# Second residual, norm and router phase rescheduled from two tiles per round to one tile per round beside the shared-expert rounds

A Trainium2 kernel in raw Bass, reviewed for correctness before it was run.

## The reference

~~~python
import numpy as np
import jax
import jax.numpy as jnp
def _softmax(x, axis=-1):
    return jax.nn.softmax(x, axis=axis)
def _gelu(x):
    return jax.nn.gelu(x, approximate=True)
def _silu(x):
    return jax.nn.silu(x)
def _sigmoid(x):
    return jax.nn.sigmoid(x)
def _layernorm(x, axis=-1, eps=1e-05):
    m = jnp.mean(x, axis=axis, keepdims=True)
    v = jnp.var(x, axis=axis, keepdims=True)
    return (x - m) / jnp.sqrt(v + eps)
def _scatter_add(tgt, idx, src, axis=0):
    return tgt.at[idx].add(src)
def _segment_sum(src, seg, n):
    return jax.ops.segment_sum(src, seg, n)
kernel_name = 'mk_decoder_preln_d1_seqx_r4_79a0c9'
def setup_inputs(seed: int=0):
    np.random.seed(seed)
    _w = jnp.asarray
    def _rec_inputs():
        import jax
        import jax.numpy as jnp
        _rk = jax.random.key(seed)
        x = -0.000125 + 0.9999 * jax.random.normal(jax.random.fold_in(_rk, 1), (4, 512, 512), jnp.float32)
        _lenS = 512 - jax.random.randint(jax.random.fold_in(_rk, 7), (4,), 0, max(1, 512 // 4) + 1, jnp.int32)
        _lenS2 = 512 - jax.random.randint(jax.random.fold_in(_rk, 8), (4,), 0, max(1, 512 // 4) + 1, jnp.int32)
        itok_BxS_13_99985 = jax.random.randint(jax.random.fold_in(_rk, 11), (4, 512), 13, 99986, jnp.int32)
        _ctx_2048P = jax.random.normal(jax.random.fold_in(_rk, 12), (4, 16, 512), jnp.float32)
        _ctx_2048c = jax.random.dirichlet(jax.random.fold_in(_rk, 512), 0.3 * jnp.ones((16,), jnp.float32), (4, 512))
        _ctx_2048t = jnp.einsum('bsk,bkd->bsd', _ctx_2048c, _ctx_2048P)
        _ctx_2048t = _ctx_2048t * jax.lax.rsqrt(jnp.mean(jnp.square(_ctx_2048t)) + 1e-12) * 0.953939
        ctx_2048 = 6.82029e-06 + 0.0200006 * (_ctx_2048t + 0.3 * jax.random.normal(jax.random.fold_in(_rk, 612), (4, 512, 512), jnp.float32))
        return (x, itok_BxS_13_99985, ctx_2048)
    x, itok_BxS_13_99985, ctx_2048 = _rec_inputs()
    def _L0_attn_setup():
        import jax, jax.numpy as jnp
        import numpy as np
        EPS_NORM = 1e-06
        EPS_Q = 1e-05
        def rmsnorm(x, g):
            var = jnp.mean(jnp.square(x), axis=-1, keepdims=True)
            return x * jax.lax.rsqrt(var + EPS_NORM) * g
        def act_quant(x):
            scale = 127.0 / jnp.clip(jnp.max(jnp.abs(x), axis=-1, keepdims=True), EPS_Q, None)
            return jnp.clip(jnp.round(x * scale), -128.0, 127.0) / scale
        def weight_quant(w):
            scale = 1.0 / jnp.clip(jnp.mean(jnp.abs(w)), EPS_Q, None)
            return jnp.clip(jnp.round(w * scale), -1.0, 1.0) / scale
        def ste(x, fn):
            return x + jax.lax.stop_gradient(fn(x) - x)
        def bitlinear(x, w, g):
            xn = rmsnorm(x, g)
            xq = ste(xn, act_quant)
            wq = ste(w, weight_quant)
            return jnp.einsum('bsd,od->bso', xq, wq)
        key = jax.random.key(seed)
        k1, k2, k3 = jax.random.split(key, 3)
        B, S, D, I = (4, 1024, 512, 1408)
        x = jax.random.normal(k1, (B, S, D), dtype=jnp.float32)
        w_gate = jax.random.normal(k2, (2 * I, D), dtype=jnp.float32) * D ** (-0.5)
        g_gate = jnp.ones((D,), dtype=jnp.float32)
        w_down = jax.random.normal(k3, (D, I), dtype=jnp.float32) * I ** (-0.5)
        g_down = jnp.ones((I,), dtype=jnp.float32)
        return {'x': x, 'w_gate': w_gate, 'g_gate': g_gate, 'w_down': w_down, 'g_down': g_down}
    _L0_attn_all = _L0_attn_setup()
    _L0_attn_in = {k: v for k, v in _L0_attn_all.items() if k in ('w_gate', 'g_gate', 'w_down', 'g_down')}
    del _L0_attn_all
    def _L0_xattn_setup():
        import jax, jax.numpy as jnp
        import numpy as np
        B, S, D = (4, 1024, 512)
        E = 4
        F = 2048 // E
        VOCAB = 25000
        key = jax.random.key(seed)
        k1, k2, k3, k4, k5 = jax.random.split(key, 5)
        hidden_states = jax.random.normal(k1, (B, S, D), dtype=jnp.float32)
        token_ids = jax.random.randint(k2, (B, S), 0, VOCAB, dtype=jnp.int64)
        Wg = jax.random.normal(k3, (E, F, D), dtype=jnp.float32) * 0.02
        Wu = jax.random.normal(k4, (E, F, D), dtype=jnp.float32) * 0.02
        Wd = jax.random.normal(k5, (E, D, F), dtype=jnp.float32) * 0.02
        return {'hidden_states': hidden_states, 'token_ids': token_ids, 'Wg': Wg, 'Wu': Wu, 'Wd': Wd}
    _L0_xattn_all = _L0_xattn_setup()
    _L0_xattn_in = {k: v for k, v in _L0_xattn_all.items() if k in ()}
    del _L0_xattn_all
    def _L0_ffn_setup():
        import jax, jax.numpy as jnp
        import numpy as np
        H = 512
        I = 352
        E = 8
        TOP_K = 2
        N_SHARED = 2
        IS = N_SHARED * I
        key = jax.random.key(seed)
        ks = jax.random.split(key, 8)
        s_h = 1.0 / np.sqrt(H)
        s_i = 1.0 / np.sqrt(I)
        s_is = 1.0 / np.sqrt(IS)
        return {'hidden_states': jax.random.normal(ks[0], (1, 512, H), jnp.float32), 'gate_w': jax.random.normal(ks[1], (E, H), jnp.float32) * s_h, 'w_gate': jax.random.normal(ks[2], (E, H, I), jnp.float32) * s_h, 'w_up': jax.random.normal(ks[3], (E, H, I), jnp.float32) * s_h, 'w_down': jax.random.normal(ks[4], (E, I, H), jnp.float32) * s_i, 'sw_gate': jax.random.normal(ks[5], (H, IS), jnp.float32) * s_h, 'sw_up': jax.random.normal(ks[6], (H, IS), jnp.float32) * s_h, 'sw_down': jax.random.normal(ks[7], (IS, H), jnp.float32) * s_is}
    _L0_ffn_all = _L0_ffn_setup()
    _L0_ffn_in = {k: v for k, v in _L0_ffn_all.items() if k in ('gate_w', 'w_gate', 'w_up', 'w_down', 'sw_gate', 'sw_up', 'sw_down')}
    del _L0_ffn_all
    return {'x': x, 'itok_BxS_13_99985': itok_BxS_13_99985, 'ctx_2048': ctx_2048, 'L0_attn_w_gate': _L0_attn_in['w_gate'], 'L0_attn_g_gate': _L0_attn_in['g_gate'], 'L0_attn_w_down': _L0_attn_in['w_down'], 'L0_attn_g_down': _L0_attn_in['g_down'], 'L0_ffn_gate_w': _L0_ffn_in['gate_w'], 'L0_ffn_w_gate': _L0_ffn_in['w_gate'], 'L0_ffn_w_up': _L0_ffn_in['w_up'], 'L0_ffn_w_down': _L0_ffn_in['w_down'], 'L0_ffn_sw_gate': _L0_ffn_in['sw_gate'], 'L0_ffn_sw_up': _L0_ffn_in['sw_up'], 'L0_ffn_sw_down': _L0_ffn_in['sw_down']}
def reference(x, itok_BxS_13_99985, ctx_2048, L0_attn_w_gate, L0_attn_g_gate, L0_attn_w_down, L0_attn_g_down, L0_ffn_gate_w, L0_ffn_w_gate, L0_ffn_w_up, L0_ffn_w_down, L0_ffn_sw_gate, L0_ffn_sw_up, L0_ffn_sw_down):
    import jax
    import jax.numpy as jnp
    def _L0_attn_ref(x, w_gate, g_gate, w_down, g_down):
        import jax, jax.numpy as jnp
        import numpy as np
        EPS_NORM = 1e-06
        EPS_Q = 1e-05
        def rmsnorm(x, g):
            var = jnp.mean(jnp.square(x), axis=-1, keepdims=True)
            return x * jax.lax.rsqrt(var + EPS_NORM) * g
        def act_quant(x):
            scale = 127.0 / jnp.clip(jnp.max(jnp.abs(x), axis=-1, keepdims=True), EPS_Q, None)
            return jnp.clip(jnp.round(x * scale), -128.0, 127.0) / scale
        def weight_quant(w):
            scale = 1.0 / jnp.clip(jnp.mean(jnp.abs(w)), EPS_Q, None)
            return jnp.clip(jnp.round(w * scale), -1.0, 1.0) / scale
        def ste(x, fn):
            return x + jax.lax.stop_gradient(fn(x) - x)
        def bitlinear(x, w, g):
            xn = rmsnorm(x, g)
            xq = ste(xn, act_quant)
            wq = ste(w, weight_quant)
            return jnp.einsum('bsd,od->bso', xq, wq)
        y = bitlinear(x, w_gate, g_gate)
        gate, v = jnp.split(y, 2, axis=-1)
        swiglu_out = gate * jax.nn.sigmoid(gate) * v
        z = bitlinear(swiglu_out, w_down, g_down)
        return z
    def _L0_xattn_ref(hidden_states, token_ids, Wg, Wu, Wd):
        import jax, jax.numpy as jnp
        import numpy as np
        B, S, D = (4, 1024, 512)
        E = 4
        F = 2048 // E
        VOCAB = 25000
        tokens_per_expert = VOCAB // E
        tid = jnp.clip(token_ids, 0, VOCAB - 1)
        expert_ids = jnp.minimum(tid // tokens_per_expert, E - 1)
        out = jnp.zeros_like(hidden_states)
        for e in range(E):
            g = jax.nn.silu(jnp.einsum('bsd,fd->bsf', hidden_states, Wg[e]))
            u = jnp.einsum('bsd,fd->bsf', hidden_states, Wu[e])
            y = jnp.einsum('bsf,df->bsd', g * u, Wd[e])
            out = jnp.where((expert_ids == e)[..., None], y, out)
        return out
    def _L0_ffn_ref(hidden_states, gate_w, w_gate, w_up, w_down, sw_gate, sw_up, sw_down):
        import jax, jax.numpy as jnp
        import numpy as np
        H = 512
        I = 352
        E = 8
        TOP_K = 2
        N_SHARED = 2
        IS = N_SHARED * I
        B, S, _ = hidden_states.shape
        x = hidden_states.reshape(-1, H)
        N = x.shape[0]
        logits = x @ gate_w.T
        scores = jax.nn.softmax(logits, axis=-1)
        topk_w, topk_i = jax.lax.top_k(scores, TOP_K)
        g = jnp.einsum('nh,ehi->eni', x, w_gate)
        u = jnp.einsum('nh,ehi->eni', x, w_up)
        h = jax.nn.silu(g) * u
        eo = jnp.einsum('eni,eih->enh', h, w_down)
        combine = jnp.zeros((N, E), x.dtype).at[jnp.arange(N)[:, None], topk_i].add(topk_w)
        y = jnp.einsum('ne,enh->nh', combine, eo)
        sh = jax.nn.silu(x @ sw_gate) * (x @ sw_up)
        y = y + sh @ sw_down
        return y.reshape(B, S, H)
    x = x + _L0_attn_ref(_layernorm(x, axis=-1), L0_attn_w_gate, L0_attn_g_gate, L0_attn_w_down, L0_attn_g_down)
    x = x + _L0_xattn_ref(_layernorm(x, axis=-1), itok_BxS_13_99985, ctx_2048, ctx_2048, ctx_2048)
    x = x + _L0_ffn_ref(_layernorm(x, axis=-1), L0_ffn_gate_w, L0_ffn_w_gate, L0_ffn_w_up, L0_ffn_w_down, L0_ffn_sw_gate, L0_ffn_sw_up, L0_ffn_sw_down)
    return x
_drawn_inputs = setup_inputs
def setup_inputs(seed=0):
    import zlib
    import numpy as np
    out = dict(_drawn_inputs(seed))
    spreads = {'L0_attn_g_gate': (1.0, 0.2), 'L0_attn_g_down': (1.0, 0.2)}
    factors = {}
    for name, (base, spread) in spreads.items():
        noise = np.random.default_rng([zlib.crc32(name.encode()), seed]).standard_normal(out[name].shape)
        drawn = base * np.exp(spread * noise) if base else spread * noise
        out[name] = jnp.asarray(drawn.astype(out[name].dtype))
    for name, factor in factors.items():
        out[name] = (out[name] * factor).astype(out[name].dtype)
    return out
~~~

## The kernel before

This version passed the check below.

Parts that the change does not touch are left out, as marked.

~~~python
from collections import namedtuple
from contextlib import ExitStack
import numpy as np
import concourse.bass as bass
import concourse.mybir as mybir
F32, F16, BF16 = mybir.dt.float32, mybir.dt.float16, mybir.dt.bfloat16
I32 = mybir.dt.int32
ALU = mybir.AluOpType
ACT = mybir.ActivationFunctionType
AX = mybir.AxisListType
P = 128
D = 512
KD = D // P
N = 2048
T = N // P
IA = 1408
KI = IA // P
CW = 352
HALVES = 2
CA = IA // CW
E_B, E_C = 4, 8
J_B = T + E_B - 1
J_C = 2 * T + E_C - 1
VOCAB = 25000
PER_EXPERT = VOCAB // E_B
IC = 352
ICP = 384
IS = 704
SHARES = IS // IC
SLOT = KD * 2 * IC + (ICP // P) * D
LOADS_PER_SLOT = 4
CHUNK = SLOT // LOADS_PER_SLOT
SLOTS = SHARES + E_C
CHUNKS = SLOTS * LOADS_PER_SLOT
assert SHARES == 2 and CHUNK * LOADS_PER_SLOT == SLOT
EPS_LN, EPS_RMS, EPS_Q = 1e-5, 1e-6, 1e-5
MAGIC = 12582912.0
SCALE_B, SCALE_C = 256.0, 64.0
R0 = 20
R1 = R0 + J_C
TILES = SHARES * T + J_C
PAIRS = T // 2
S_ROUNDS = PAIRS
SELS = 8
Step = namedtuple("Step", "t u h first")
def pipeline(engine, count, stages, begin=None, end=None, kind=None):
    todo = [(g, stage, *(span[0] if span else (0, count))) for g, stage, *span in stages]
    begin = min(g + lo for g, _, lo, _ in todo) if begin is None else begin
    end = max(g + hi for g, _, _, hi in todo) if end is None else end
    k_lo, k_hi = kind or (0, count)
    first = max(begin, max(g + max(lo, k_lo) + 2 for g, _, lo, _ in todo))
    turns = max(0, (min(end, min(g + min(hi, k_hi) for g, _, _, hi in todo)) - first) // 2)
    def straight(rounds):
        for r in rounds:
            for g, stage, lo, hi in todo:
                if lo <= r - g < hi:
                    stage(Step(r - g, (r - g) % 2, (r - g) // 2, r - g))
    if turns == 0:
        straight(range(begin, end))
        return
    straight(range(begin, first))
    with engine.Fori(0, turns) as i:
        for c in range(2):
            for g, stage, _, _ in todo:
                t = first + c - g
                stage(Step(i * 2 + t, t % 2, i + t // 2, t))
    straight(range(first + 2 * turns, end))
def routed(s):
    return R0 <= s.first < R1
def shared_part(s):
    k = s.first - (0 if s.first < R0 else J_C)
    return s.h + (k // SHARES - s.first // 2), k % SHARES
def results_before(s):
    if routed(s):
        return s.t - (R0 - R0 // SHARES)
    return shared_part(s)[0] + (0 if s.first < R0 else J_C)
def rows_slot(s):
    return s.u if routed(s) else (s.first - shared_part(s)[1]) % 2
def output_pair(s):
    k = s.first - (TILES - PAIRS)
    return s.t - (TILES - PAIRS), k % 2, s.h + (k // 2 - s.first // 2)
def of_pair(stage, i):
    return lambda s: stage(Step(s.t * 2 + i, i, s.t, s.first * 2 + i))
def before(engine, sem, t, back, per=1):
    if isinstance(t, int) and t < back:
        return
    engine.wait_ge(sem, (t - (back - 1)) * per)
def build(nc, x, tok, wgate, wdown, ggate, gdown, ctxt, gatew, wmoe, out):
    ctx = ExitStack()
    with ctx:
        def sb(name, shape, dt):
            return ctx.enter_context(nc.sbuf_tensor(name, shape, dt))
        def sem(name):
            return ctx.enter_context(nc.semaphore(name))
        def two(name):
            return [sem(f"{name}{i}") for i in range(2)]
        def dram(name, shape, dt):
            return nc.dram_tensor(name, shape, dt, kind="Internal").ap()
# ... lines 99 to 105 left out
        class Carver:
            def __init__(self, tensor, slot, slots):
                self.flat, self.at, self.end = tensor, slot * SLOT, (slot + slots) * SLOT
            def take(self, n, dt):
                words = n * (2 if dt == F32 else 1)
                view = self.flat[:, self.at:self.at + words]
                self.at += words
                assert self.at <= self.end
                return view if dt == F16 else view.bitcast(dt)
        stage_hi, stage_lo = Carver(w_hi, 0, 4), Carver(w_lo, 0, 4)
        OG = 2 * IA
# ... lines 117 to 212 left out
        banks = ctx.enter_context(nc.psum_tensor("banks", [P, 8, 512], F32))
# ... lines 214 to 248 left out
        s_x2, s_st, s_mo, s_rs, s_small = sem("s_x2"), sem("s_st"), sem("s_mo"), sem("s_rs"), sem("s_small")
        s_h, s_hi, s_lo, s_x2out, s_hout = sem("s_h"), sem("s_hi"), sem("s_lo"), two("s_x2out"), two("s_hout")
        s_T, s_ev, s_lg, s_lgev = sem("s_T"), sem("s_ev"), sem("s_lg"), sem("s_lgev")
        pad_done = sem("pad_done")
        exp_done = sem("exp_done")
        c_idx, c_shared, c_rows, c_T, c_ev = sem("c_idx"), two("c_shared"), two("c_rows"), sem("c_T"), sem("c_ev")
        c_gu, c_sil, c_p, c_pT = sem("c_gu"), sem("c_sil"), sem("c_p"), sem("c_pT")
        c_hi_s, c_lo_s, c_dn, c_yev, c_out = sem("c_phi"), sem("c_plo"), sem("c_dn"), sem("c_yev"), two("c_out")
# ... lines 257 to 259 left out
        CTX = 2 * D
        CTX_CHUNKS = E_B * KD * D // CTX
        ctx_span = (0, CTX_CHUNKS)
        CTX_LAG = T + 3 - CTX_CHUNKS
        HALF = T // 2
        def tiles(ap, t):
            return ap[bass.ds(t * P, P), :]
        def alone(engine, name, s, value):
            engine.wait_ge(s, value)
            engine.sem_inc(passed[name], 1)
        def slot_9_free(engine):
            engine.wait_ge(s_lg, T)
            engine.wait_ge(s_hi, T)
            engine.wait_ge(s_lo, T)
            for u in range(2):
                engine.wait_ge(s_hout[u], 16 * HALF)
                engine.wait_ge(s_x2out[u], 16 * HALF)
        last = (TILES - PAIRS, TILES)
        W_B = J_B // 2 * 2
        W_REST = CHUNKS - W_B
        W_FREE = W_REST - LOADS_PER_SLOT
        W_LAG = -6
        pairs = (0, PAIRS)
        assert W_LAG + W_FREE >= S_ROUNDS and W_LAG + W_REST <= R0
        block = ctx.enter_context(nc.Block())
        @block.sync
        def _(sp):
            sp.dma_start(tokI[:], tok[:]).then_inc(tok_in, 16)
            sp.dma_start(gg, ggate.broadcast_to([P, D])).then_inc(gains_in, 16)
            sp.dma_start(gw32[:], gatew[:]).then_inc(gains_in, 16)
            for k in range(KD):
                sp.dma_start(wg32[k], wgate[:, k * OG:(k + 1) * OG]).then_inc(wg_in[k], 16)
                if k < 2:
                    sp.dma_start(xin[k], tiles(x, k)).then_inc(x_in[k], 16)
            sp.dma_start(wd32, wdown[:]).then_inc(wd_in, 16)
            def load_x(s):
                if isinstance(s.t, int) and s.t < 2:
                    return
# ... lines 298 to 315 left out
            stages = [(3, store_x1), (1, load_res), (CTX_LAG - 1, load_ctx, ctx_span), (3, store_hb), (-5, load_x)]
            pipeline(sp, T, stages, end=-2)
            sp.wait_ge(tern_done, KD)
            sp.dma_start(gd, gdown.broadcast_to([P, IA])).then_inc(gd_in, 16)
# ... lines 320 to 331 left out
            pipeline(sp, J_B, [(-1, b_load, (0, W_B)), (1, b_store)])
            def s_load(s):
                before(sp, s_x2out[s.u], s.h, 1, 16)
                before(sp, s_h, s.t, 2)
                sp.dma_start(xS[s.u], tiles(x1_d, s.t)).then_inc(s_x[s.u], 16)
            def s_storex2(s):
                sp.wait_ge(s_x2, s.t + 1)
                sp.dma_start(tiles(x2_d, s.t), xS[s.u]).then_inc(s_x2out[s.u], 16)
            def s_storeh(s):
                sp.wait_ge(s_hi, s.t + 1)
                sp.wait_ge(s_lo, s.t + 1)
                sp.dma_start(tiles(hC_d, s.t), rowsS[s.u]).then_inc(s_hout[s.u], 16)
            def s_stored(s):
                alone(sp, "sp", s_hout[s.u], (s.h + 1) * 16)
                alone(sp, "sp", s_x2out[s.u], (s.h + 1) * 16)
            def s_loadw(s):
                load_w(s.t + W_B, s.u, True)
            def c_rows_in(s):
                tile, half = shared_part(s)
                if half > 0 or isinstance(s.t, int) and s.t == 0:
# ... lines 352 to 355 left out
                sp.dma_start(rows[s.u][:], tiles(hC_d, tile)).then_inc(c_shared[s.u], 16)
            def c_sum_in(s):
                tile, half = shared_part(s)
                if half > 0:
                    return
                if isinstance(s.t, int) and s.t == 0:
                    sp.wait_ge(b_out[0], 16 * ((J_B + 1) // 2))
                if isinstance(s.t, int) and s.first == R1 + (R1 - J_C) % SHARES:
                    sp.wait_ge(c_out[0], 16 * ((J_C + 1) // 2))
                if not (isinstance(s.t, int) and s.t == 0):
                    alone(sp, "sp", sh_out, tile * 16)
                sp.dma_start(yrow[0][:], tiles(x2_d, tile)).then_inc(sh_x, 16)
            def c_store(s):
                if routed(s):
                    sp.wait_ge(c_yev, results_before(s) + 1)
                    sp.dma_start(tiles(yC_d, s.t - R0), yrow[s.u][:]).then_inc(c_out[s.u], 16)
                    return
                tile, half = shared_part(s)
                if half == SHARES - 1:
                    sp.wait_ge(c_yev, results_before(s) + 1)
                    sp.dma_start(tiles(x3_d, tile), yrow[0][:]).then_inc(sh_out, 16)
            sp.wait_ge(x1_out[0], 16 * HALF)
            sp.wait_ge(x1_out[1], 16 * HALF)
            sp.wait_ge(b_y, J_B)
            shared_first, shared_last = (0, R0), (R1, TILES)
            w_rest = (0, W_REST)
            pipeline(sp, TILES, [(W_LAG - 1, s_loadw, w_rest), (-1, of_pair(s_stored, 0), pairs), (-1, of_pair(s_stored, 1), pairs),
                                 (-2, c_rows_in, shared_first),
                                 (-2, of_pair(s_storex2, 0), pairs), (-2, of_pair(s_storeh, 0), pairs),
                                 (-3, of_pair(s_load, 0), pairs),
                                 (-2, of_pair(s_storex2, 1), pairs), (-2, of_pair(s_storeh, 1), pairs),
                                 (-3, of_pair(s_load, 1), pairs), (1, c_store), (0, c_sum_in, shared_first)],
                     end=S_ROUNDS)
            pipeline(sp, TILES, [(W_LAG - 1, s_loadw, w_rest), (-2, c_rows_in, shared_first), (1, c_store),
                                 (0, c_sum_in, shared_first)], begin=S_ROUNDS, end=R0, kind=(0, R0))
            pipeline(sp, TILES, [(1, c_store)], begin=R0, end=R1 - 2, kind=(R0, R1))
            def f_load(s):
                pair, odd, turn = output_pair(s)
                if isinstance(pair, int) and pair == 0:
                    sp.wait_ge(c_dn, R1)
                alone(sp, "sp", sh_out, (pair + 1) * 32)
                for i in range(2):
                    slot, t = odd * 2 + i, pair * 2 + i
                    if not (isinstance(pair, int) and pair < 2):
                        alone(sp, "sp", f_out[slot], turn * 16)
                    sp.dma_start(xF[slot], tiles(x3_d, t)).then_inc(f_x[slot], 16)
            def f_store(s):
                pair, odd, _ = output_pair(s)
                for i in range(2):
                    alone(sp, "sp", f_o, pair * 2 + (i + 1))
                    sp.dma_start(tiles(out, pair * 2 + i), xF[odd * 2 + i]).then_inc(f_out[odd * 2 + i], 16)
            pipeline(sp, TILES, [(-2, c_rows_in, shared_last), (1, f_load, (TILES - PAIRS, TILES - 1)), (1, c_store),
                                 (0, c_sum_in, shared_last), (1, f_load, (TILES - 1, TILES)), (2, f_store, last)], begin=R1 - 2)
            for slot in range(4):
                sp.wait_ge(f_out[slot], 16 * T // 4)
        @block.gpsimd
        def _(pool):
            for m in (eyeF, onesF):
                pool.memset(m[:], 0.0 if m is eyeF else 1.0).then_inc(const_steps, 1)
            pool.memset(triH[:], 1.0).then_inc(const_steps, 1)
            pool.memset(onesH[:], 1.0).then_inc(consts, 1)
# ... lines 417 to 464 left out
            def h_lo(s):
# ... lines 466 to 468 left out
                pool.tensor_tensor(rows[s.u][:, D:2 * D], hA, rows[s.u][:, 0:D], ALU.subtract).then_inc(lo_done, 1)
            pipeline(pool, T, [(-2, small_x), (1, small_g), (3, small_b), (0, lambda s: gains(s, 0)),
                               (0, lambda s: gains(s, 1)), (3, h_lo)])
            def gather(s, order, done, index, inv, dst, table, t0=0):
                pool.tensor_copy(index[s.u][:], inv[:, bass.ds(s.t - t0, 1)]).then_inc(order, 1)
                alone(pool, "pool", order, s.t + (1 - t0))
                pool.indirect_dma_start(out=dst[s.u][:] if dst is rows else dst[s.u], out_offset=None, in_=table[:, :],
                                        in_offset=bass.IndirectOffsetOnAxis(ap=index[s.u][:], axis=0)).then_inc(done[s.u], 16)
            for u in range(2):
                pool.wait_ge(hb_out[u], 16 * HALF)
            pool.wait_ge(routeB, 1)
            def b_gather(s):
                if not (isinstance(s.t, int) and s.t < 2):
                    alone(pool, "pool", b_T, s.t - 1)
                    alone(pool, "pool", b_rows[s.u], s.h * 16)
                gather(s, b_idx, b_rows, idx, invB, rows, hB_d)
            pipeline(pool, J_B, [(-1, b_gather)])
            for u in range(2):
                pool.wait_ge(b_out[u], 16 * ((J_B + 1 - u) // 2))
                pool.wait_ge(b_rows[u], 16 * ((J_B + 1 - u) // 2))
            def s_gather(s):
                if not (isinstance(s.t, int) and s.t < 2):
                    alone(pool, "pool", s_x2, s.t - 1)
                    alone(pool, "pool", s_y[s.u], s.h * 16)
                gather(s, s_idx, s_y, idx, posB[:, 0], yS, yB_d)
            def s_rstd(s):
                alone(pool, "pool", s_mo, s.t + 1)
                rsqrt_chain(s_small, s.t, mv1[:, 1:2], EPS_LN, var1[:], rstd1[:], s_rs)
            def s_w(s):
                if isinstance(s.t, int) and s.t == W_FREE:
                    slot_9_free(pool)
                alone(pool, "pool", w_scaled, s.t + 1)
                at = bass.ds((s.t + W_B) * CHUNK, CHUNK)
                pool.tensor_tensor(w_lo[:, at], wstage[s.u][:], w_hi[:, at], ALU.subtract).then_inc(wlo_done, 1)
            pipeline(pool, R0, [(-2, of_pair(s_rstd, 0), pairs), (-3, of_pair(s_gather, 0), pairs), (-2, of_pair(s_rstd, 1), pairs),
                                (-3, of_pair(s_gather, 1), pairs), (W_LAG, s_w, (0, W_REST))], end=S_ROUNDS)
            pipeline(pool, R0, [(W_LAG, s_w, (0, W_REST))], begin=S_ROUNDS)
            for u in range(2):
                pool.wait_ge(s_hout[u], 16 * HALF)
                pool.wait_ge(s_y[u], 16 * HALF)
            pool.wait_ge(routeC, 1)
            def c_gather(s):
                alone(pool, "pool", c_T, results_before(s) - (0 if isinstance(s.t, int) and s.t == R0 else 1))
                if not (isinstance(s.t, int) and s.t < R0 + 2):
                    alone(pool, "pool", c_rows[s.u], (s.h - R0 // 2) * 16)
                gather(s, c_idx, c_rows, idx, invC, rows, hC_d, R0)
            pipeline(pool, TILES, [(-1, c_gather, (R0, R1))], kind=(R0, R1))
            for u in range(2):
                pool.wait_ge(c_out[u], 16 * ((J_C + 1 - u) // 2))
            def f_gather(s):
                pair, odd, turn = output_pair(s)
                for i in range(2):
                    slot, n = odd * 2 + i, pair * 2 + i
                    if not (isinstance(pair, int) and pair < 2):
                        alone(pool, "pool", f_o, n - 3)
                        alone(pool, "pool", f_y[slot], turn * 32)
# ... lines 525 to 527 left out
                    for c in range(2):
                        pool.indirect_dma_start(out=yF[c][slot], out_offset=None, in_=yC_d[:, :],
                                                in_offset=bass.IndirectOffsetOnAxis(ap=idf[c][slot][:], axis=0)).then_inc(f_y[slot], 16)
            pipeline(pool, TILES, [(1, f_gather, last)])
        @block.scalar
        def _(act):
# ... lines 534 to 603 left out
            pipeline(act, T, stages, begin=1)
            def split_hi(s, first=0):
                act.wait_ge(w_in[s.u], (s.h + (first // 2 + 1)) * 16)
                act.activation(w_hi[:, bass.ds((s.t + first) * CHUNK, CHUNK)], wstage[s.u][:], ACT.Copy,
                               scale=SCALE_C).then_inc(whi_done, 1)
# ... lines 609 to 623 left out
            pipeline(act, J_B, [(-1, b_evac), (0, b_silu), (0, b_split), (0, split_hi, (0, W_B))])
            def s_split(s):
                act.wait_ge(s_h, s.t + 1)
                before(act, s_hout[s.u], s.h, 1, 16)
                before(act, s_T, s.t, 2)
                if isinstance(s.t, int) and s.t == 2:
                    act.wait_ge(c_T, 1)
                act.copy(rowsS[s.u][:, 0:D], hS).then_inc(s_hi, 1)
            def s_evac(s):
                act.wait_ge(s_T, s.t + 1)
                before(act, s_lg, s.t, 1)
                act.copy(hTS.rearrange("p a n -> p (a n)"), bank(0).bitcast(F16)).then_inc(s_ev, 1)
            def s_w(s):
                if isinstance(s.t, int) and s.t == W_FREE:
                    slot_9_free(act)
                split_hi(s, W_B)
                act.wait_ge(whi_done, s.t + (W_B + 1))
                act.activation(wstage[s.u][:], wstage[s.u][:], ACT.Copy, scale=SCALE_C).then_inc(w_scaled, 1)
            def c_evac(s):
                if rows_slot(s) != s.u:
                    return
                act.wait_ge(c_T, results_before(s) + 1)
                if not (isinstance(s.t, int) and s.t == 0):
                    two_ago = routed(s) and not (isinstance(s.t, int) and s.t == R0)
                    act.wait_ge(c_gu, s.t - 1 if two_ago else s.t)
                act.copy(hT[s.u][:].rearrange("p a n -> p (a n)"), bank(0).bitcast(F16)).then_inc(c_ev, 1)
            def c_silu(s):
                act.wait_ge(c_gu, s.t + 1)
                before(act, c_pT, s.t, 1)
                act.activation(cs[:, 0:IC], bank(1 + s.u, IC), ACT.Silu, scale=1.0 / SCALE_C).then_inc(c_sil, 1)
            def c_split(s):
                act.wait_ge(c_pT, s.t + 1)
                before(act, c_dn, s.t, 1)
                act.copy(cpT[:, 0, :], bank(5, ICP)).then_inc(c_hi_s, 1)
            act.wait_ge(b_y, J_B)
            w_rest = (0, W_REST)
            pipeline(act, TILES, [(0, c_silu), (-1, of_pair(s_evac, 0), pairs), (-2, of_pair(s_split, 0), pairs), (-1, c_evac),
                                  (0, c_split), (-1, of_pair(s_evac, 1), pairs), (-2, of_pair(s_split, 1), pairs),
                                  (W_LAG, s_w, w_rest)], end=S_ROUNDS)
            beside_stages = [(0, c_silu), (-1, c_evac), (0, c_split), (W_LAG, s_w, w_rest)]
            pipeline(act, TILES, beside_stages, begin=S_ROUNDS, end=S_ROUNDS + 2)
            act.wait_ge(exp_done, 1)
            act.activation(rt[:], rt[:], ACT.Exp).then_inc(exp_done, 1)
            pipeline(act, TILES, beside_stages, begin=S_ROUNDS + 2, end=R0, kind=(0, R0))
            pipeline(act, TILES, [(0, c_silu), (-1, c_evac), (0, c_split)], begin=R0, kind=(R0, R1))
        @block.vector
        def _(dve):
            r = [0]
            def step(ins):
                r[0] += 1
                ins.then_inc(route, 1)
                dve.wait_ge(route, r[0])
            def routing(experts, tiles_, choices, inv, experts_of, pos, done, rank_sums, inv_sums, n_mm, n_inv, n_sel, beside):
                E, C = experts, choices
# ... lines 678 to 850 left out
            pipeline(dve, T, stages, begin=1)
            def split_lo(s, first=0):
                at = bass.ds((s.t + first) * CHUNK, CHUNK)
                dve.wait_ge(whi_done, s.t + (first + 1))
                dve.scalar_tensor_tensor(out=w_lo[:, at], in0=wstage[s.u][:], scalar=SCALE_C, in1=w_hi[:, at],
                                         op0=ALU.mult, op1=ALU.subtract).then_inc(wlo_done, 1)
# ... lines 857 to 866 left out
            pipeline(dve, J_B, [(0, b_prod), (0, b_rest), (1, b_rows_out), (0, split_lo, (0, W_B))])
            def residual2(s):
                dve.wait_ge(s_x[s.u], (s.h + 1) * 16)
                dve.wait_ge(s_y[s.u], (s.h + 1) * 16)
# ... lines 871 to 878 left out
                dve.bn_aggr(mv1[:], stats1[:]).then_inc(s_mo, 1)
            def norm2(s):
                dve.wait_ge(s_rs, s.t + 1)
                before(dve, s_hi, s.t, 1)
                before(dve, s_lo, s.t, 1)
                dve.tensor_scalar(hS, xS[s.u], mv1[:, 0:1], rstd1[:], ALU.subtract, ALU.mult).then_inc(s_h, 1)
            def s_rest(s):
                dve.wait_ge(s_hi, s.t + 1)
                dve.tensor_tensor(rowsS[s.u][:, D:2 * D], hS, rowsS[s.u][:, 0:D], ALU.subtract).then_inc(s_lo, 1)
            def keep_logits(s):
                dve.wait_ge(s_lg, s.t + 1)
                dve.tensor_scalar(logits[:, bass.ds(s.t, 1), :].rearrange("p a e -> p (a e)"), bank(7, E_C),
                                  1.0 / SCALE_C, None, ALU.mult).then_inc(s_lgev, 1)
            def c_prod(s):
                dve.wait_ge(c_sil, s.t + 1)
                dve.tensor_tensor(cs[:, 0:IC], bank(3 + s.u, IC), cs[:, 0:IC], ALU.mult).then_inc(c_p, 1)
            def c_rest(s):
                dve.wait_ge(c_hi_s, s.t + 1)
                dve.tensor_tensor(cpT[:, 1, :], bank(5, ICP), cpT[:, 0, :], ALU.subtract).then_inc(c_lo_s, 1)
            def c_rows_out(s):
                if not routed(s):
                    tile, half = shared_part(s)
                    if half == SHARES - 1:
                        dve.wait_ge(c_dn, s.t + 1)
                        dve.wait_ge(sh_x, (tile + 1) * 16)
                        dve.scalar_tensor_tensor(out=yrow[0][:], in0=bank(6), scalar=1.0 / SCALE_C ** 2, in1=yrow[0][:],
                                                 op0=ALU.mult, op1=ALU.add).then_inc(c_yev, 1)
                    return
                dve.wait_ge(c_dn, s.t + 1)
                if isinstance(s.t, int) and s.t == R0:
                    dve.wait_ge(sh_out, R0 // SHARES * 16)
                    dve.wait_ge(b_out[1], 16 * (J_B // 2))
                if not (isinstance(s.t, int) and s.t < R0 + 2):
                    dve.wait_ge(c_out[s.u], (s.h - R0 // 2) * 16)
                dve.tensor_copy(yrow[s.u][:], bank(6)).then_inc(c_yev, 1)
            dve.wait_ge(b_y, J_B)
            dve.memset(cs[:, IC:ICP], 0.0).then_inc(pad_done, 1)
            beside_stages = [(0, c_prod), (0, c_rest), (1, c_rows_out)]
            pipeline(dve, TILES, [(-2, of_pair(residual2, 0), pairs), (0, c_prod), (0, of_pair(keep_logits, 1), pairs),
                                  (-2, of_pair(norm2, 0), pairs), (-2, of_pair(residual2, 1), pairs),
                                  (-2, of_pair(s_rest, 0), pairs), (-1, of_pair(keep_logits, 0), pairs), (0, c_rest),
                                  (-2, of_pair(norm2, 1), pairs), (1, c_rows_out), (-2, of_pair(s_rest, 1), pairs)], end=S_ROUNDS)
            rounds_beside = iter(range(S_ROUNDS, TILES))
            def beside():
                r = next(rounds_beside)
                pipeline(dve, TILES, beside_stages, begin=r, end=r + 1)
            dve.wait_ge(s_lgev, T)
            step(dve.tensor_copy(rt2[:, 0], logits[:]))
            iota_e = iotaF[:, 0:E_C].rearrange("p (a e) -> p a e", a=1).broadcast_to([P, T, E_C])
            def over_e(ap):
                return ap.rearrange("p (t a) -> p t a", a=1).broadcast_to([P, T, E_C])
            for c in range(2):
                step(dve.tensor_reduce(m12[:, c, :], rt2[:, 0], AX.X, ALU.max))
                step(dve.tensor_tensor(oh12[:, c], rt2[:, 0], over_e(m12[:, c, :]), ALU.not_equal))
                step(dve.tensor_scalar(oh12[:, c], oh12[:, c], 64.0, None, ALU.mult))
                step(dve.tensor_tensor(oh12[:, c], oh12[:, c], iota_e, ALU.add))
                step(dve.tensor_reduce(wsum[:], oh12[:, c], AX.X, ALU.min))
# ... lines 936 to 949 left out
            for c in range(2):
                step(dve.tensor_tensor(rt2[:, 0], oh12[:, c], rt[:], ALU.mult))
                step(dve.tensor_reduce(posF[:, 0], rt2[:, 0], AX.X, ALU.add))
                step(dve.tensor_tensor(wtop[c][:], posF[:, 0], wsum[:], ALU.mult))
            pipeline(dve, TILES, beside_stages, begin=next(rounds_beside), end=R0, kind=(0, R0))
            pipeline(dve, TILES, [(0, c_prod), (0, c_rest), (1, c_rows_out)], begin=R0, end=R1 + 2, kind=(R0, R1))
            def f_sum(s, i):
# ... lines 957 to 969 left out
        def _(pe):
            def route_sums(experts, n_mm, b):
                E = experts
# ... lines 973 to 1029 left out
            pipeline(pe, T, stages, begin=1)
            def turn_rows(source, done):
                for k in range(2 * KD):
                    mm = pe.transpose(bank(0).bitcast(F16)[:, k * P:(k + 1) * P], source[:, k * P:(k + 1) * P], eyeH[:])
# ... lines 1034 to 1040 left out
            def b_turn(s):
                pe.wait_ge(b_rows[s.u], (s.h + 1) * 16)
                before(pe, b_ev, s.t, 1)
                turn_rows(rows[s.u], b_T)
            expert = {}
            def b_first(s):
# ... lines 1047 to 1049 left out
                e = pe.value_load(expB[0:1, bass.ds(s.t, 1)], min_val=0, max_val=E_B - 1)
                split_product(bank(1 + s.u), lambda k, p: hT[s.u][:, p * KD + k, :],
                              lambda k, p: (c_hi, c_lo)[p][:, bass.ds(e * (KD * D) + k * D, D)], KD).then_inc(b_t, 1)
            def b_turn_a(s):
                pe.wait_ge(b_a, s.t + 1)
                before(pe, b_lo, s.t, 1)
                for k in range(KD):
                    mm = pe.transpose(bank(3, P, k * P), bs[s.u][:, k * P:(k + 1) * P], eyeF[:])
                mm.then_inc(b_aT, 1)
            def b_second(s):
                pe.wait_ge(b_lo, s.t + 1)
                before(pe, b_yev, s.t, 2)
                pe.sem_inc(passed["pe"], 1)
                e = pe.value_load(expB[0:1, bass.ds(s.t, 1)], min_val=0, max_val=E_B - 1)
                split_product(bank(4 + s.u), lambda k, p: bpT[s.u][:, p, k * P:(k + 1) * P],
                              lambda k, p: (c_hi, c_lo)[p][:, bass.ds(e * (KD * D) + k * D, D)], KD).then_inc(b_y, 1)
            pe.wait_ge(ctx_lo, CTX_CHUNKS)
            pe.wait_ge(x1_done, T)
            pipeline(pe, J_B, [(0, b_first), (-1, b_turn), (1, b_second), (0, b_turn_a)])
            def s_turn(s, i):
                pe.wait_ge(s_hi, s.t * 2 + (i + 1))
                pe.wait_ge(s_lo, s.t * 2 + (i + 1))
                turned = s.h + (s.u if i == 0 else 1)
                if not (isinstance(turned, int) and turned == 0):
                    pe.wait_ge(c_ev, turned)
                turn_rows(rowsS[i], s_T)
            def s_router(s):
                pe.wait_ge(s_ev, s.t + 1)
                before(pe, s_lgev, s.t, 1)
                split_product(bank(7, E_C), lambda k, p: hTS[:, p * KD + k, :],
                              lambda k, p: (gw_hi, gw_lo)[p][:, k * E_C:(k + 1) * E_C], KD).then_inc(s_lg, 1)
            def c_turn(s):
                if rows_slot(s) != s.u:
                    return
                pe.wait_ge(s_ev, s.t * 2 + 1 if s.first < PAIRS else T)
                if not (isinstance(s.t, int) and s.t == 0):
                    pe.wait_ge(c_ev, results_before(s))
                if routed(s):
                    pe.wait_ge(c_rows[s.u], (s.h - (R0 // 2 - 1)) * 16)
                elif s.first >= R1:
                    pe.wait_ge(c_shared[s.u], (shared_part(s)[0] - (R0 // SHARES - 1)) * 16)
                elif not (isinstance(s.t, int) and s.t == 0):
                    pe.wait_ge(c_shared[s.u], shared_part(s)[0] * 16)
                turn_rows(rowsS[0] if isinstance(s.t, int) and s.t == 0 else rows[s.u], c_T)
            def slot_of(s):
                if not routed(s):
                    return shared_part(s)[1] * SLOT
                e = pe.value_load(expC[0:1, bass.ds(s.t - R0, 1)], min_val=0, max_val=E_C - 1)
                return e * SLOT + SHARES * SLOT
            def weights(slot, p, at, n):
                return (w_hi, w_lo)[p][:, bass.ds(slot + at, n)]
            def c_gate_up(s):
                pe.wait_ge(c_ev, results_before(s) + 1)
                before(pe, c_p, s.t, 2)
                pe.sem_inc(passed["pe"], 1)
                slot = slot_of(s)
                for half in range(2):
                    mm = split_product(bank(1 + 2 * half + s.u, IC), lambda k, p: hT[rows_slot(s)][:, p * KD + k, :],
                                       lambda k, p: weights(slot, p, (2 * k + half) * IC, IC), KD)
                mm.then_inc(c_gu, 1)
            def c_turn_p(s):
                pe.wait_ge(c_p, s.t + 1)
                before(pe, c_lo_s, s.t, 1)
                for k in range(ICP // P):
                    mm = pe.transpose(bank(5, P, k * P), cs[:, k * P:(k + 1) * P], eyeF[:])
                mm.then_inc(c_pT, 1)
            def c_down(s):
                half = 0 if routed(s) else shared_part(s)[1]
                pe.wait_ge(c_lo_s, s.t + 1)
                if half == 0 and not (isinstance(s.t, int) and s.t == 0):
                    pe.wait_ge(c_yev, results_before(s))
                pe.sem_inc(passed["pe"], 1)
                slot = slot_of(s)
                split_product(bank(6), lambda k, p: cpT[:, p, k * P:(k + 1) * P],
                              lambda k, p: weights(slot, p, KD * 2 * IC + k * D, D), ICP // P,
                              half == 0, routed(s) or half == SHARES - 1).then_inc(c_dn, 1)
            c_stages = [(0, c_gate_up), (-1, c_turn), (1, c_down), (0, c_turn_p)]
            pe.wait_ge(gw_done, 2)
            pe.wait_ge(wlo_done, SHARES * LOADS_PER_SLOT)
            pe.wait_ge(b_yev, J_B)
            pe.wait_ge(pad_done, 1)
            pipeline(pe, TILES, [(0, c_gate_up), (0, of_pair(s_router, 1), pairs), (-1, lambda s: s_turn(s, 0), pairs), (1, c_down),
                                 (-1, of_pair(s_router, 0), pairs), (-1, c_turn), (0, c_turn_p),
                                 (-1, lambda s: s_turn(s, 1), pairs)], end=S_ROUNDS)
            pipeline(pe, TILES, c_stages, begin=S_ROUNDS, end=S_ROUNDS + 3)
            pe.wait_ge(s_lgev, T)
            route_sums(E_C, 2, 7)
            pipeline(pe, TILES, c_stages, begin=S_ROUNDS + 3, end=S_ROUNDS + 4)
            groups = S_ROUNDS + 4
            for r in range(groups, groups + 2 * T // SELS):
                pipeline(pe, TILES, c_stages, begin=r, end=r + 1)
                route_inverse(bank(7, J_C, 256), J_C, range((r - groups) * SELS, (r - groups + 1) * SELS), 2 * T, 2 * T // SELS)
            pipeline(pe, TILES, c_stages, begin=groups + 2 * T // SELS, end=R0, kind=(0, R0))
            pe.wait_ge(routeC, 1)
            pe.wait_ge(wlo_done, CHUNKS)
            pipeline(pe, TILES, c_stages, begin=R0, kind=(R0, R1))
def layouts(x, tok, w_gate, g_gate, w_down, g_down, ctx, gate_w, we_gate, we_up, we_down, sw_gate, sw_up, sw_down):
    def steps(w):
        return w.reshape(-1, P, w.shape[1]).transpose(1, 0, 2)
# ... lines 1149 to 1168 left out
_NAMES = ["x", "itok_BxS_13_99985", "L0_attn_w_gate", "L0_attn_g_gate", "L0_attn_w_down", "L0_attn_g_down", "ctx_2048",
          "L0_ffn_gate_w", "L0_ffn_w_gate", "L0_ffn_w_up", "L0_ffn_w_down", "L0_ffn_sw_gate", "L0_ffn_sw_up", "L0_ffn_sw_down"]
def kernel(**inputs):
# ... lines 1172 to 1176 left out
    args = {n[3:]: nc.dram_tensor(n, a.shape, mybir.dt.from_np(a.dtype), kind="ExternalInput").ap() for n, a in arrays.items()}
    out = nc.dram_tensor("out_x", (N, D), F32, kind="ExternalOutput").ap()
# ... lines 1179 to 1182 left out
~~~

## The change

The phase that adds the second residual, normalises, splits to fp16 and computes router logits used to process a pair of tiles in each of 8 rounds, beside the shared-expert work. It now processes one tile per round, so each shared-expert round carries less extra work and the `of_pair` wrapper is no longer needed. `R0` rises from 20 to 24, so 12 shared tiles run before the routed part and the later routing steps and weight loads still fit. Stage offsets and `W_LAG` are retuned on every engine to match.

~~~diff
--- before.py
+++ after.py
@@ -35,13 +35,13 @@
 assert SHARES == 2 and CHUNK * LOADS_PER_SLOT == SLOT
 EPS_LN, EPS_RMS, EPS_Q = 1e-5, 1e-6, 1e-5
 MAGIC = 12582912.0
 SCALE_B, SCALE_C = 256.0, 64.0
-R0 = 20
+R0 = 24
 R1 = R0 + J_C
 TILES = SHARES * T + J_C
 PAIRS = T // 2
-S_ROUNDS = PAIRS
+S_ROUNDS = T - 1
 SELS = 8
 Step = namedtuple("Step", "t u h first")
 def pipeline(engine, count, stages, begin=None, end=None, kind=None):
     todo = [(g, stage, *(span[0] if span else (0, count))) for g, stage, *span in stages]
@@ -78,10 +78,8 @@
     return s.u if routed(s) else (s.first - shared_part(s)[1]) % 2
 def output_pair(s):
     k = s.first - (TILES - PAIRS)
     return s.t - (TILES - PAIRS), k % 2, s.h + (k // 2 - s.first // 2)
-def of_pair(stage, i):
-    return lambda s: stage(Step(s.t * 2 + i, i, s.t, s.first * 2 + i))
 def before(engine, sem, t, back, per=1):
     if isinstance(t, int) and t < back:
         return
     engine.wait_ge(sem, (t - (back - 1)) * per)
@@ -277,10 +275,10 @@
         last = (TILES - PAIRS, TILES)
         W_B = J_B // 2 * 2
         W_REST = CHUNKS - W_B
         W_FREE = W_REST - LOADS_PER_SLOT
-        W_LAG = -6
-        pairs = (0, PAIRS)
+        W_LAG = -2
+        whole = (0, T)
         assert W_LAG + W_FREE >= S_ROUNDS and W_LAG + W_REST <= R0
         block = ctx.enter_context(nc.Block())
         @block.sync
         def _(sp):
@@ -378,15 +376,11 @@
             sp.wait_ge(x1_out[1], 16 * HALF)
             sp.wait_ge(b_y, J_B)
             shared_first, shared_last = (0, R0), (R1, TILES)
             w_rest = (0, W_REST)
-            pipeline(sp, TILES, [(W_LAG - 1, s_loadw, w_rest), (-1, of_pair(s_stored, 0), pairs), (-1, of_pair(s_stored, 1), pairs),
-                                 (-2, c_rows_in, shared_first),
-                                 (-2, of_pair(s_storex2, 0), pairs), (-2, of_pair(s_storeh, 0), pairs),
-                                 (-3, of_pair(s_load, 0), pairs),
-                                 (-2, of_pair(s_storex2, 1), pairs), (-2, of_pair(s_storeh, 1), pairs),
-                                 (-3, of_pair(s_load, 1), pairs), (1, c_store), (0, c_sum_in, shared_first)],
-                     end=S_ROUNDS)
+            pipeline(sp, TILES, [(W_LAG - 1, s_loadw, w_rest), (-2, s_stored, whole), (-2, c_rows_in, shared_first),
+                                 (-3, s_storex2, whole), (-3, s_storeh, whole), (-5, s_load, whole), (1, c_store),
+                                 (0, c_sum_in, shared_first)], end=S_ROUNDS)
             pipeline(sp, TILES, [(W_LAG - 1, s_loadw, w_rest), (-2, c_rows_in, shared_first), (1, c_store),
                                  (0, c_sum_in, shared_first)], begin=S_ROUNDS, end=R0, kind=(0, R0))
             pipeline(sp, TILES, [(1, c_store)], begin=R0, end=R1 - 2, kind=(R0, R1))
             def f_load(s):
@@ -499,10 +493,9 @@
                     slot_9_free(pool)
                 alone(pool, "pool", w_scaled, s.t + 1)
                 at = bass.ds((s.t + W_B) * CHUNK, CHUNK)
                 pool.tensor_tensor(w_lo[:, at], wstage[s.u][:], w_hi[:, at], ALU.subtract).then_inc(wlo_done, 1)
-            pipeline(pool, R0, [(-2, of_pair(s_rstd, 0), pairs), (-3, of_pair(s_gather, 0), pairs), (-2, of_pair(s_rstd, 1), pairs),
-                                (-3, of_pair(s_gather, 1), pairs), (W_LAG, s_w, (0, W_REST))], end=S_ROUNDS)
+            pipeline(pool, R0, [(-4, s_gather, whole), (-3, s_rstd, whole), (W_LAG, s_w, (0, W_REST))], end=S_ROUNDS)
             pipeline(pool, R0, [(W_LAG, s_w, (0, W_REST))], begin=S_ROUNDS)
             for u in range(2):
                 pool.wait_ge(s_hout[u], 16 * HALF)
                 pool.wait_ge(s_y[u], 16 * HALF)
@@ -656,10 +649,9 @@
                 before(act, c_dn, s.t, 1)
                 act.copy(cpT[:, 0, :], bank(5, ICP)).then_inc(c_hi_s, 1)
             act.wait_ge(b_y, J_B)
             w_rest = (0, W_REST)
-            pipeline(act, TILES, [(0, c_silu), (-1, of_pair(s_evac, 0), pairs), (-2, of_pair(s_split, 0), pairs), (-1, c_evac),
-                                  (0, c_split), (-1, of_pair(s_evac, 1), pairs), (-2, of_pair(s_split, 1), pairs),
+            pipeline(act, TILES, [(0, c_silu), (-1, c_evac), (-3, s_split, whole), (-2, s_evac, whole), (0, c_split),
                                   (W_LAG, s_w, w_rest)], end=S_ROUNDS)
             beside_stages = [(0, c_silu), (-1, c_evac), (0, c_split), (W_LAG, s_w, w_rest)]
             pipeline(act, TILES, beside_stages, begin=S_ROUNDS, end=S_ROUNDS + 2)
             act.wait_ge(exp_done, 1)
@@ -913,12 +905,10 @@
                 dve.tensor_copy(yrow[s.u][:], bank(6)).then_inc(c_yev, 1)
             dve.wait_ge(b_y, J_B)
             dve.memset(cs[:, IC:ICP], 0.0).then_inc(pad_done, 1)
             beside_stages = [(0, c_prod), (0, c_rest), (1, c_rows_out)]
-            pipeline(dve, TILES, [(-2, of_pair(residual2, 0), pairs), (0, c_prod), (0, of_pair(keep_logits, 1), pairs),
-                                  (-2, of_pair(norm2, 0), pairs), (-2, of_pair(residual2, 1), pairs),
-                                  (-2, of_pair(s_rest, 0), pairs), (-1, of_pair(keep_logits, 0), pairs), (0, c_rest),
-                                  (-2, of_pair(norm2, 1), pairs), (1, c_rows_out), (-2, of_pair(s_rest, 1), pairs)], end=S_ROUNDS)
+            pipeline(dve, TILES, [(-3, residual2, whole), (0, c_prod), (-1, keep_logits, whole), (-3, norm2, whole),
+                                  (-3, s_rest, whole), (0, c_rest), (1, c_rows_out)], end=S_ROUNDS)
             rounds_beside = iter(range(S_ROUNDS, TILES))
             def beside():
                 r = next(rounds_beside)
                 pipeline(dve, TILES, beside_stages, begin=r, end=r + 1)
@@ -1065,15 +1055,14 @@
                               lambda k, p: (c_hi, c_lo)[p][:, bass.ds(e * (KD * D) + k * D, D)], KD).then_inc(b_y, 1)
             pe.wait_ge(ctx_lo, CTX_CHUNKS)
             pe.wait_ge(x1_done, T)
             pipeline(pe, J_B, [(0, b_first), (-1, b_turn), (1, b_second), (0, b_turn_a)])
-            def s_turn(s, i):
-                pe.wait_ge(s_hi, s.t * 2 + (i + 1))
-                pe.wait_ge(s_lo, s.t * 2 + (i + 1))
-                turned = s.h + (s.u if i == 0 else 1)
-                if not (isinstance(turned, int) and turned == 0):
-                    pe.wait_ge(c_ev, turned)
-                turn_rows(rowsS[i], s_T)
+            def s_turn(s):
+                pe.wait_ge(s_hi, s.t + 1)
+                pe.wait_ge(s_lo, s.t + 1)
+                if not (isinstance(s.t, int) and s.t == 0):
+                    pe.wait_ge(c_ev, s.h + s.u)
+                turn_rows(rowsS[s.u], s_T)
             def s_router(s):
                 pe.wait_ge(s_ev, s.t + 1)
                 before(pe, s_lgev, s.t, 1)
                 split_product(bank(7, E_C), lambda k, p: hTS[:, p * KD + k, :],
@@ -1127,11 +1116,10 @@
             pe.wait_ge(gw_done, 2)
             pe.wait_ge(wlo_done, SHARES * LOADS_PER_SLOT)
             pe.wait_ge(b_yev, J_B)
             pe.wait_ge(pad_done, 1)
-            pipeline(pe, TILES, [(0, c_gate_up), (0, of_pair(s_router, 1), pairs), (-1, lambda s: s_turn(s, 0), pairs), (1, c_down),
-                                 (-1, of_pair(s_router, 0), pairs), (-1, c_turn), (0, c_turn_p),
-                                 (-1, lambda s: s_turn(s, 1), pairs)], end=S_ROUNDS)
+            pipeline(pe, TILES, [(0, c_gate_up), (-1, c_turn), (-1, s_router, whole), (1, c_down), (-2, s_turn, whole),
+                                 (0, c_turn_p)], end=S_ROUNDS)
             pipeline(pe, TILES, c_stages, begin=S_ROUNDS, end=S_ROUNDS + 3)
             pe.wait_ge(s_lgev, T)
             route_sums(E_C, 2, 7)
             pipeline(pe, TILES, c_stages, begin=S_ROUNDS + 3, end=S_ROUNDS + 4)
~~~

## The check

The check is the build for the chip, then a run in the instruction-level simulator with its race detector on. The run must end, and the outputs must be finite and agree with the reference within bounds. The ways it can end:

A. it passes
B. a data race: two accesses to the same memory (SBUF, PSUM or DRAM) that nothing orders, a PSUM bank conflict among them
C. a semaphore race: a wait that different increments can meet, or an increment or clear that is not ordered with a wait and can change what the wait sees
D. deadlock or hang: instructions wait on each other for ever, whether the build finds the cycle, the simulator stops, or the run times out
E. NaN or inf turns up in an output or on the way
F. wrong values: finite, but they differ from the reference by more than the check allows
G. a read of memory that was never written or still holds another tile's data, or an access out of bounds
H. the build refuses the kernel: no space, an operand or instruction that the hardware rules do not allow, or a check of the builder such as low-precision accumulation
I. the chip stops the program with an error

## The review, before the run

Constants after the change: T=16, J_C=39, R0=24, R1=63, TILES=71, PAIRS=8, S_ROUNDS=15, W_B=18, W_REST=22, W_FREE=18. The assert holds: -2+18=16 ≥ 15 and -2+22=20 ≤ 24. `shared_part` stays consistent: at first=63, k=24, which gives half 0 of tile 12. PE routing rounds are 19 to 22 and round 23 ends at R0.

**Loads, xS, yS.** At round r SP runs `s_storex2(r+3)` and then `s_load(r+5)`. The load waits for `s_x2out[u]` and for `s_h` of tile r+3, so xS[u] is free. `s_gather(t)` waits `s_x2 ≥ t-1`, which protects yS[u]. Safe.

**mv1, rstd1, hS.** `norm2(t)` waits `s_rs ≥ t+1`, and `residual2(t+1)` waits `s_h ≥ t+1` before its `bn_aggr` overwrites mv1. hS is guarded by `s_hi` and `s_lo`. Safe.

**rowsS.** `s_split(t)` waits for `s_hout[u]`, for `s_T ≥ t-1` and, at t=2 in a straight round, for `c_T ≥ 1`. Safe.

**hTS and bank 7.** `s_evac(t)` waits `s_lg ≥ t`. `s_router(t)` waits `s_ev ≥ t+1` and `s_lgev ≥ t`. Safe.

**hC_d and x2_d.** `s_stored(t)` precedes `c_rows_in(t)` in the same round. The tiles read have index t/2, so they are stored by then. Safe.

**Bank 0.** `s_turn` and `c_turn` both write it, and `s_evac` and `c_evac` read it. The new `s_turn` waits `c_ev ≥ s.h + s.u`. That counts the c_turns before it: 1 for tiles 1 and 2, and 2 for tiles 3 and 4. `s_router(t-1)`, earlier in the same PE round, waits for the preceding `s_evac`. This side is right.

The other side is `c_turn`, which the diff does not touch: `pe.wait_ge(s_ev, s.t * 2 + 1 if s.first < PAIRS else T)`. The value 2t+1 belonged to the pair schedule. There, `s_turn` of tile 2t came just before `c_turn(t)` in round t-1. In the new schedule `c_turn(t)` runs in round t-1, when PE has issued only `s_turn(0..t)`. The largest value `s_ev` can reach by then is t+1.

PE trace for `[(0, c_gate_up), (-1, c_turn), (-1, s_router, whole), (1, c_down), (-2, s_turn, whole), (0, c_turn_p)]`. Here begin is -2 and the loop starts at round 3, so these rounds are straight code:
- Round -2: `s_turn(0)`.
- Round -1: `c_turn(0)` waits `s_ev ≥ 1`, which is met. Then `s_router(0)` and `s_turn(1)`.
- Round 0: `c_gate_up(0)`; `c_turn(1)` is skipped by `rows_slot`. Then `s_router(1)`, `s_turn(2)` and `c_turn_p(0)`.
- Round 1: `c_gate_up(1)`, then `c_turn(2)` waits `s_ev ≥ 5`.

At that wait `s_T` is 3, so `s_evac(0..2)` can bring `s_ev` only to 3. `s_evac(3)` needs `s_T ≥ 4`, which comes from `s_turn(3)`, later in this same PE round. PE is in order, so it never gets there.

The other engines then stop:
- ACT waits in `c_evac(2)` for `c_T ≥ 2`.
- DVE waits in `keep_logits(2)` for `s_lg ≥ 3`.
- SP waits in `s_storeh(4)` for `s_hi ≥ 5`.
- Pool waits in `s_rstd(5)` for `s_mo ≥ 6`.

No visible code but `s_evac` increments `s_ev`, and `s_router`'s own `t+1` wait confirms that count.

The same line fails later too. In the loop `s.first` is 4 or 5, so t=12 would ask for 25 of 16. At `c_turn(14)` in round 13, the `else T` branch asks for 16 before `s_turn(15)` is issued.

The accesses traced before round 1 show no race, and the numerics of each stage are unchanged. The least trusted place is the `s_ev` wait in `c_turn`.

Chances: A 2%, B 3%, C 1%, D 92%, E 0.5%, F 0.5%, G 0.5%, H 0.5%, I 0%.

Forecast: D

## The result

The version deadlocked.

~~~text
DeadlockException: Deadlock detected!
simulate(): machine quiescent with 6 timeline(s) still parked — deadlock:
  core 0 I-1595: parked on SemWait { wait: SyncWait { sync_type: semaphore, id: 178, ant_name: Some("w_scaled"), wait_mode: sem_ge_reg, wait_value: None, wait_reg: Some("Pool_tmp_1540") }, receive_overhead_ns: 8 }
  core 0 I-2713: parked on SemWait { wait: SyncWait { sync_type: semaphore, id: 223, ant_name: Some("c_T"), wait_mode: sem_ge_imm, wait_value: Some(2), wait_reg: None }, receive_overhead_ns: 4 }
  core 0 I-369: parked on SemWait { wait: SyncWait { sync_type: semaphore, id: 206, ant_name: Some("s_hi"), wait_mode: sem_ge_imm, wait_value: Some(5), wait_reg: None }, receive_overhead_ns: 0 }
  core 0 I-4341: parked on SemWait { wait: SyncWait { sync_type: semaphore, id: 214, ant_name: Some("s_lg"), wait_mode: sem_ge_imm, wait_value: Some(3), wait_reg: None }, receive_overhead_ns: 7 }
  core 0 I-4344: parked on DeviceAcquire { device: Engine { engine: DVE, component: WAIT_STAGE }, role: OTHER, parts: DeviceParts { mask: 65535, mode: 0 } }
  core 0 I-6599: parked on SemWait { wait: SyncWait { sync_type: semaphore, id: 213, ant_name: Some("s_ev"), wait_mode: sem_ge_imm, wait_value: Some(5), wait_reg: None }, receive_overhead_ns: 12 }
  Core 0: PE waits for ACT, ACT waits for PE.
  The program has branches, so an instruction said to be still to come may never run.
  Core 0: PE is stuck at I-6599 (EventSemaphore, just before kernel.py:1023): s_ev (Sem213) is 3 and must be >= 5. ACT I-2721 (TensorCopy, kernel.py:628) would add 1, but comes 5 instructions after I-2713, where ACT is stuck; 4 more instructions would add to it.
  Core 0: ACT is stuck at I-2713 (EventSemaphore, just before kernel.py:642): c_T (Sem223) is 1 and must be >= 2. PE I-6607 (Matmult, kernel.py:1023) would add 1, but comes 8 instructions after I-6599, where PE is stuck; 17 more instructions would add to it.
  Core 0: PL is stuck at I-1595 (EventSemaphore, just before kernel.py:496): w_scaled (Sem178) is 3 and must be >= 4. ACT I-2728 (Activation, kernel.py:634) would add 1, but comes 9 instructions after I-2713, where ACT is stuck; 10 more instructions would add to it.
  Core 0: DVE is stuck at I-4341 (TensorScalarPtr, kernel.py:882): s_lg (Sem214) is 2 and must be >= 3. PE I-6621 (Matmult, kernel.py:1028) would add 1, but comes 21 instructions after I-6599, where PE is stuck; 5 more instructions would add to it.
[cut]
~~~

## The repair

A later version passed the same check. Against the failing version:

~~~diff
--- before.py
+++ after.py
@@ -1064,19 +1064,19 @@
                 turn_rows(rowsS[s.u], s_T)
             def s_router(s):
                 pe.wait_ge(s_ev, s.t + 1)
                 before(pe, s_lgev, s.t, 1)
                 split_product(bank(7, E_C), lambda k, p: hTS[:, p * KD + k, :],
                               lambda k, p: (gw_hi, gw_lo)[p][:, k * E_C:(k + 1) * E_C], KD).then_inc(s_lg, 1)
             def c_turn(s):
                 if rows_slot(s) != s.u:
                     return
-                pe.wait_ge(s_ev, s.t * 2 + 1 if s.first < PAIRS else T)
+                pe.wait_ge(s_ev, s.t + 1 if s.first < S_ROUNDS else T)
                 if not (isinstance(s.t, int) and s.t == 0):
                     pe.wait_ge(c_ev, results_before(s))
                 if routed(s):
                     pe.wait_ge(c_rows[s.u], (s.h - (R0 // 2 - 1)) * 16)
                 elif s.first >= R1:
                     pe.wait_ge(c_shared[s.u], (shared_part(s)[0] - (R0 // SHARES - 1)) * 16)
                 elif not (isinstance(s.t, int) and s.t == 0):
                     pe.wait_ge(c_shared[s.u], shared_part(s)[0] * 16)
                 turn_rows(rowsS[0] if isinstance(s.t, int) and s.t == 0 else rows[s.u], c_T)
~~~

## Why

The fault is a wait value left over from the old schedule, in a line that the change did not touch. `c_turn` still says `pe.wait_ge(s_ev, s.t * 2 + 1 if s.first < PAIRS else T)`.

That wait guards PSUM bank 0. `s_turn` and `c_turn` both transpose into it through `turn_rows`. `s_evac` copies the `s_turn` result out and adds 1 to `s_ev`. `c_turn` must therefore wait until the last tile that `s_turn` put there has been copied.

In the old PE list, `s_turn(s, 0)` at offset -1 stood before `c_turn` at offset -1. In round t-1 it turned tile 2t before `c_turn(t)`, so the right count was 2t+1. In the new list `c_turn` has offset -1 and `s_turn` has offset -2 and stands after it. When PE reaches `c_turn(t)` in round t-1, the last `s_turn` was tile t, issued in round t-2. `s_ev` can then reach at most t+1.

At t=0 both formulas give 1. At t=1 `rows_slot(s) != s.u` returns early. The first difference is t=2, in round 1, which is straight code on PE (its loop starts at round 3) and on ACT (round 2).

- PE, round 1, in code order: `c_gate_up(1)`, then `c_turn(2)` (wait `s_ev` >= 5, then the transposes that add to `c_T`), `s_router(2)`, `c_down(0)`, `s_turn(3)`, `c_turn_p(1)`.
- ACT, round 1, in code order: `c_silu(1)`, then `c_evac(2)` (wait `c_T` >= 2), `s_split(4)`, `s_evac(3)`, `c_split(1)`, `s_w(3)`.

ACT has run `s_evac(0)` to `s_evac(2)`, hence "s_ev (Sem213) is 3 and must be >= 5". The next increment, `s_evac(3)`, stands behind `c_evac(2)`. That waits for the transposes of `c_turn(2)`, which stand behind PE's wait. The tool says the same: "PE waits for ACT, ACT waits for PE."

The cycle closes a second way. `s_evac(3)` needs `s_T` >= 4, and `s_turn(3)` comes later in PE's own round 1.

The other engines follow. SP waits in `s_storeh(4)` for `s_hi` >= 5, which `s_split(4)` would give. DVE waits in `keep_logits(2)` for `s_lg` >= 3, which `s_router(2)` would give. Pool waits in its `s_w(3)` for `w_scaled` >= 4, which ACT's `s_w(3)` would give.

The repair is one line: `pe.wait_ge(s_ev, s.t + 1 if s.first < S_ROUNDS else T)`. At t=2 it asks for 3, which is already there. This cures the fault and does not weaken the guard. Increment t+1 is `s_evac(t)`, the copy of exactly the tile that was last in bank 0.

Both halves of the edit are needed by count. `PAIRS` is 8, so the old condition would send the straight-code `c_turn(14)` of round 13 to the `else T` branch. It would then wait for 16 before `s_turn(15)`, which comes later in that round. With `S_ROUNDS` = 15 it asks for 15. From t=16 on, `T` is right, because `s_turn(15)` was issued in round 13. An edit of only one half was not run.

Nothing else differs between the failing and the passing version. `R0 = 24`, `W_LAG = -2`, the stage offsets on the other engines and the new `c_ev` wait in `s_turn` therefore did not have to change for the kernel to pass. The evidence does not show whether the new schedule is faster.

## On a chip

A chip would hang too: both waits are real semaphore waits in in-order instruction streams, and neither increment can be reached. The Trainium skill's "Debugging Trainium Hangs" lists an unsatisfiable set of semaphore waits as a cause of kernel-level hangs; the rest follows from the code, and no chip run is shown.

## The review in hindsight

The review forecast D and named the line. The deciding step was to look at the other writer of bank 0 after finding the new `s_turn` wait right, and to set the unchanged `2t+1` against the new stage order: "The largest value `s_ev` can reach by then is t+1." The straight rounds then gave the place, and the tool confirmed `s_ev` at 3 against 5, `c_T` at 1 against 2, `s_lg` >= 3 and `s_hi` >= 5. Its remark on the `else T` branch at t=14 matches the second half of the repair.

One detail is wrong: "Pool waits in `s_rstd(5)` for `s_mo ≥ 6`." The tool shows Pool at `w_scaled` >= 4. Pool's list ends with `(W_LAG, s_w, (0, W_REST))`, so in round 1 `s_w(3)` comes after `s_rstd(4)` and before any `s_rstd(5)`. It needs ACT's `s_w(3)`, which stands behind `c_evac(2)`. Reading Pool's list to its end would have shown this. The forecast does not depend on it.

## What to carry to other kernels

When the number of tiles per round or the order of stages changes, recompute every wait that counts another stage's increments, including waits in stages the change does not edit. Where each increment depends on work that the waiting engine itself issues (as `s_evac` depends on `s_turn` here), count how much of that work stands before the wait in code order; a wait value above what that work can yield can never be met. Check the boundary constants in such conditions as well (here `PAIRS` against `S_ROUNDS`), and start with the first index at which the old and new formulas differ.
